# A change to a kernel

A Trainium2 kernel in Tile. Each change is traced through the code before it is run; then its result is given, and at the end why.

## The inputs

From the reference program:

~~~python
kernel_name = 'mk_macaron_d1_jaxref_r4_a65c74'
~~~

The reference program's inputs, by name, type and shape:

~~~text
L0_attn_x: float32 [8, 1024, 256]
L0_attn_gamma_h: float32 [256]
L0_attn_wq_h: float32 [256, 512]
L0_attn_wkv_h: float32 [256, 1024]
L0_attn_wo_h: float32 [512, 256]
L0_attn_ln_g: float32 [256]
L0_attn_ln_b: float32 [256]
L0_attn_wqkv_l: float32 [256, 1536]
L0_attn_wo_l: float32 [512, 256]
L0_attn_rt_q: float32 [256]
L0_attn_rt_kv: float32 [256]
L0_ffn_router_w: float32 [256, 8]
L0_ffn_router_b: float32 [8]
L0_ffn_W1: float32 [8, 256, 128]
L0_ffn_b1: float32 [8, 128]
L0_ffn_W2: float32 [8, 128, 256]
L0_ffn_b2: float32 [8, 256]
~~~

## The kernel

This version passes the check below. Parts that the changes do not touch are left out, as marked.

~~~python
from contextlib import ExitStack
import concourse.bass as bass
import concourse.tile as tile
from concourse import mybir
from concourse.bass import ts
from concourse.masks import make_identity
from concourse._compat import with_exitstack
F32 = mybir.dt.float32
F32R = mybir.dt.float32r
BF16 = mybir.dt.bfloat16
I32 = mybir.dt.int32
AF = mybir.ActivationFunctionType
ALU = mybir.AluOpType
AX = mybir.AxisListType
PSUM = bass.MemoryType.PSUM
DRAM = bass.MemoryType.DRAM
SP = mybir.EngineType.SP
SYNC = mybir.DependencyInfo(mybir.DependencyClass.Sync, mybir.DependencyReason.DATA)
P = 128
B, N, D = 8, 1024, 256
NT = N // P
KD = D // P
E, FE = 8, 128
H, DH, W = 8, 64, 64
INNER = H * DH
NP_ = H // 2
NSEL = 256
HALF = 512
NB = 2 * NT + E - 1
EPS = 1e-5
NEG = -3.0e38
@with_exitstack
def macaron(
    ctx: ExitStack,
    tc: tile.TileContext,
# ... lines 36 to 51 left out
):
    nc = tc.nc
    ve, ac, po, pe = nc.vector, nc.scalar, nc.gpsimd, nc.tensor
    cons = ctx.enter_context(tc.tile_pool(name="cons", bufs=1))
    dram = ctx.enter_context(tc.tile_pool(name="dram", bufs=1, space=DRAM))
    def const(shape, name, dt=F32):
        return cons.tile(shape, dt, tag=name, name=name)
    def load(pool, src, name):
        t = pool.tile(list(src.shape), F32, tag=name, name=name)
        nc.scalar.dma_start(out=t, in_=src)
        return t
# ... lines 63 to 65 left out
    ident = const([P, P], "ident")
# ... lines 67 to 69 left out
    before = const([P, P], "before", BF16)
# ... lines 71 to 75 left out
    after = const([P, P], "after", BF16)
# ... lines 77 to 88 left out
    )
    def iota(shape, name, pattern, base, chan, dt=F32):
        t = const(shape, name, dt)
        po.iota(
            t, pattern=pattern, base=base, channel_multiplier=chan,
            allow_small_or_imprecise_dtypes=True,
        )
        return t
# ... lines 97 to 105 left out
    x1d = [dram.tile([N, D + 1], F32, tag=f"x1d{b}", name=f"x1d{b}") for b in range(B)]
    hrd = [dram.tile([N, D], F32, tag=f"hrd{b}", name=f"hrd{b}") for b in range(B)]
    xg = [dram.tile([NB * P, D], F32, tag=f"xg{i}", name=f"xg{i}") for i in range(2)]
    yg = [dram.tile([NB * P, D], F32, tag=f"yg{i}", name=f"yg{i}") for i in range(2)]
    b2hl = const([2 * E, D], "b2hl", F32R)
    mv2 = const([P, B, NT, 2], "mv2")
    rs2 = const([P, B, NT], "rs2")
    def split(dst_hi, dst_lo, src):
        ve.tensor_copy(dst_hi, src)
        ve.tensor_tensor(dst_lo, src, dst_hi, op=ALU.subtract)
    with tc.tile_pool(name="init", bufs=1) as ip:
        zero = ip.tile([P, 4, D], F32, tag="zero", name="zero")
        po.memset(zero, 0.0)
        for g in xg:
            for b in range(0, NB, 4):
                n = min(4, NB - b)
                nc.sync.dma_start(
                    out=g[b * P : (b + n) * P, :].rearrange("(t p) d -> p t d", p=P),
                    in_=zero[:, :n, :],
                )
        b2_sb = ip.tile([2 * E, D], F32, tag="b2_sb", name="b2_sb")
        for i in range(2):
            nc.scalar.dma_start(out=b2_sb[i * E : (i + 1) * E, :], in_=b2)
        b2h = ip.tile([2 * E, D], F32R, tag="b2h", name="b2h")
        b2l = ip.tile([2 * E, D], F32R, tag="b2l", name="b2l")
        split(b2h, b2l, b2_sb)
        nc.sync.dma_start(out=b2hl.bitcast(F32)[:E, :], in_=b2h.bitcast(F32)[:E, :])
        nc.sync.dma_start(out=b2hl.bitcast(F32)[E:, :], in_=b2l.bitcast(F32)[E:, :])
    def stats(pool, src, mv, rstd, n):
        st = pool.tile([P, NT, 6], F32, tag="st", name=f"st_{n}", bufs=2)
        vs = pool.tile([P, NT], F32, tag="vs", name=f"vs_{n}", bufs=2)
        for t in range(NT):
            ve.bn_stats(st[:, t, :], src[:, t, :])
            ve.bn_aggr(mv[:, t, :], st[:, t, :])
        ve.tensor_scalar_add(vs, mv[:, :, 1], EPS)
        po.tensor_tensor(rstd, vs, mhalf, op=ALU.pow)
    def normalise(dst, src, mv, rstd, t):
        ve.tensor_scalar(
            dst, src, mv[:, t, 0:1], rstd[:, t : t + 1], op0=ALU.subtract, op1=ALU.mult
        )
    def small(pool, shape, name, n, dt=F32, bufs=1):
        return pool.tile(shape, dt, tag=name, name=f"{name}_{n}", bufs=bufs)
    def ffn(sp, pp, h, par, n):
        def bank(name):
            return pp.tile([P, HALF], F32, tag="f", name=f"{name}_{n}")
        mv = small(sp, [P, NT, 2], "mv", n, bufs=2)
        rstd = small(sp, [P, NT], "rstd", n, bufs=2)
        stats(sp, h, mv, rstd, n)
        y = small(sp, [P, NT, D], "y", n)
        for t in range(NT):
            normalise(y[:, t, :], h[:, t, :], mv, rstd, t)
        lg = small(sp, [P, NT, E], "lg", n)
        for hf in range(2):
            yT = small(sp, [P, KD, HALF], "yT", f"{n}_{hf}")
            for k in range(KD):
                pt = bank(f"pt{hf}{k}")
                for i in range(4):
                    pe.transpose(pt[:, ts(i, P)], y[:, 4 * hf + i, ts(k, P)], ident)
                ac.copy(yT[:, k, :], pt)
            pl = bank(f"pl{hf}")
            for i in range(4):
                for k in range(KD):
# ... lines 168 to 176 left out
            )
        def over_e(a):
            return a.unsqueeze(2).to_broadcast([P, NT, E])
        oh = small(sp, [P, 2, NT, E], "oh", n)
# ... lines 181 to 190 left out
            ve.tensor_tensor(key, cur, over_e(top[:, k, :]), op=ALU.is_equal)
            ve.tensor_tensor(
                key, key, first.unsqueeze(1).to_broadcast([P, NT, E]), op=ALU.mult
            )
            ve.tensor_reduce(kmx, key, axis=AX.X, op=ALU.max)
            ve.tensor_tensor(oh[:, k], key, over_e(kmx), op=ALU.is_equal)
        gt = small(sp, [P, 2, NT], "gt", n)
        rr = small(sp, [P, NT], "rr", n)
        ve.tensor_tensor(rr, top[:, 1, :], top[:, 0, :], op=ALU.subtract)
        ac.activation(rr, rr, AF.Exp)
        den = small(sp, [P, NT], "den", n)
        ve.tensor_scalar(den, rr, 1.0, 2.0, op0=ALU.add, op1=ALU.mult)
        ve.reciprocal(gt[:, 0, :], den)
        ve.tensor_tensor(gt[:, 1, :], gt[:, 0, :], rr, op=ALU.mult)
        mask = small(sp, [P, NT, E], "mask", n, BF16)
        ve.tensor_tensor(mask, oh[:, 0], oh[:, 1], op=ALU.add)
        pc = bank("pc")[:, : (NT + 1) * E].rearrange("p (t e) -> p t e", e=E)
        pe.matmul(pc[:, :NT, :], before, mask, start=True, stop=False, skip_group_check=True)
        for t in range(NT):
            pe.matmul(
                pc[:, t + 1 :, :], ones,
                mask[:, t : t + 1, :].to_broadcast([P, NT - t, E]),
# ... lines 213 to 229 left out
            op0=ALU.mult, op1=ALU.add,
        )
        for k in range(2):
            ve.tensor_tensor(oh[:, k], oh[:, k], pos, op=ALU.mult)
        sl = small(sp, [P, 2, NT], "sl", n)
        ve.tensor_reduce(sl, oh, axis=AX.X, op=ALU.add)
        slot = small(sp, [P, 2, NT], "slot", n, I32, bufs=2)
        ve.tensor_copy(slot, sl)
        ve.tensor_tensor(nb, nb, off, op=ALU.add)
        ebc = small(sp, [1, NB, E], "ebc", n)
        ve.tensor_tensor(
            ebc, blk[0:1].unsqueeze(2).to_broadcast([1, NB, E]),
            nb[0:1].unsqueeze(1).to_broadcast([1, NB, E]), op=ALU.is_ge,
        )
        ebf = small(sp, [1, NB], "ebf", n)
        ve.tensor_reduce(ebf, ebc, axis=AX.X, op=ALU.add)
        eb = small(sp, [1, NB], "eb", n, I32, bufs=2)
        ve.tensor_scalar_min(eb, ebf, float(E - 1))
        ends = small(sp, [P, 2, 2, E], "ends", n)
        for i in range(2):
# ... lines 250 to 260 left out
        hotb = small(sp, [2 * E, NB], "hotb", n, F32R, bufs=2)
        ve.scalar_tensor_tensor(
            hotb, blk[: 2 * E], col[:, 0:1], hotf, op0=ALU.is_ge, op1=ALU.mult
        )
        scat = []
        for t in range(NT):
            for k in range(2):
                i = po.indirect_dma_start(
                    out=xg[par][:, :],
                    out_offset=bass.IndirectOffsetOnAxis(ap=slot[:, k, t : t + 1], axis=0),
                    in_=y[:, t, :],
                    in_offset=None,
                ).ins
                if scat:
                    tc.declare_no_dep(i, group=f"scat_{n}", reason="slots are distinct")
                tc.add_to_no_dep_group(f"scat_{n}", i)
                scat.append(i)
        def weights(src, q0, nq, width):
            t = small(sp, [P, 4, KD * FE + 1], "rec", f"{n}_{q0}_{width}", bufs=3)
            for i in range(nq):
                e = nc.values_load(
                    eb[0:1, q0 + i : q0 + i + 1], engines=(SP,), min_val=0, max_val=E - 1,
                    skip_runtime_bounds_check_because="at most E - 1",
                )
                nc.sync.dma_start(
                    out=t[:, i, :width],
                    in_=src[bass.ds(e, 1)].rearrange("a p c -> p (a c)"),
                )
            return t
        def slots(d, q0, nq):
            return d[q0 * P : (q0 + nq) * P, :].rearrange("(t p) d -> p t d", p=P)
        act = small(sp, [P, NB, P], "act", n)
        for q0 in range(0, NB, 4):
            nq = min(4, NB - q0)
            xr = small(sp, [P, 4, D], "xr", f"{n}_{q0}", bufs=2)
            ld = nc.sync.dma_start(out=xr[:, :nq, :], in_=slots(xg[par], q0, nq)).ins
            for i in scat:
                tc.add_manual_dep(ld, i.name, SYNC, reason="rows in their slots")
            r1 = weights(wrec1, q0, nq, KD * FE + 1)
            ph = bank(f"ph{q0}").rearrange("p (i f) -> p i f", i=4)
            for i0 in range(0, nq, 2):
                ni = min(2, nq - i0)
                pt = bank(f"px{q0}{i0}").rearrange("p (i k s) -> p i k s", i=2, k=KD)
                xT = small(sp, [P, 2, KD, P], "xT", f"{n}_{q0}_{i0}", bufs=2)
                for i in range(ni):
                    for k in range(KD):
                        pe.transpose(pt[:, i, k, :], xr[:, i0 + i, ts(k, P)], ident)
                ac.copy(xT[:, :ni], pt[:, :ni])
                for i in range(ni):
                    for k in range(KD):
                        pe.matmul(
                            ph[:, i0 + i, :], r1[:, i0 + i, ts(k, FE)], xT[:, i, k, :],
                            start=(k == 0), stop=(k == KD - 1),
                        )
# ... lines 315 to 319 left out
        for q0 in range(0, NB, 4):
            nq = min(4, NB - q0)
            r2 = weights(wrec2, q0, nq, D)
            for i0 in range(0, nq, 2):
                ni = min(2, nq - i0)
                py = bank(f"py{q0}{i0}").rearrange("p (i d) -> p i d", i=2)
                for i in range(ni):
                    b = q0 + i0 + i
                    pe.matmul(
                        py[:, i, :], act[:, b, :], r2[:, i0 + i, :D], start=True, stop=False
                    )
                    pe.matmul(
                        py[:, i, :], hotb[:, b : b + 1].to_broadcast([2 * E, P]), b2hl,
                        start=False, stop=True,
                    )
                yr = small(sp, [P, 2, D], "yr", f"{n}_{q0}_{i0}", bufs=2)
                ac.copy(yr[:, :ni, :], py[:, :ni, :])
                nc.sync.dma_start(out=slots(yg[par], q0 + i0, ni), in_=yr[:, :ni, :])
        for t in range(NT):
            for k in range(2):
                r = small(sp, [P, D], "row", f"{n}_{t}_{k}", bufs=4)
                po.indirect_dma_start(
                    out=r,
                    out_offset=None,
                    in_=yg[par][:, :],
                    in_offset=bass.IndirectOffsetOnAxis(ap=slot[:, k, t : t + 1], axis=0),
                )
                ve.scalar_tensor_tensor(
                    h[:, t, :], r, gt[:, k, t : t + 1], h[:, t, :],
                    op0=ALU.mult, op1=ALU.add,
                )
    def softmax(sp, sim, width, a, n):
        m = sim.shape[1]
        nmax = small(sp, [P, 2], "nmax", n, bufs=3)[:, :m]
        ve.tensor_reduce(nmax, sim, axis=AX.X, op=ALU.max, negate=True)
        asum = small(sp, [P, 2], "asum", n, bufs=3)[:, :m]
        for i in range(m):
            ac.activation(
                a[:, i, :width], sim[:, i, :], AF.Exp, bias=nmax[:, i : i + 1],
                accum_out=asum[:, i : i + 1],
            )
        ve.reciprocal(asum, asum)
        po.tensor_tensor(
            a[:, :, :width], a[:, :, :width],
            asum.unsqueeze(2).to_broadcast([P, m, width]), op=ALU.mult,
        )
    def halves(dst_hi, dst_lo, src):
        ac.copy(dst_hi, src)
        ve.tensor_tensor(dst_lo, src, dst_hi, op=ALU.subtract)
    def fold(sp, dst, pav, width, n):
        tmp = small(sp, [DH, HALF], "tmp", n, bufs=2)
        ac.copy(tmp[:, :width], pav[DH:P, :width])
        ve.tensor_tensor(dst, pav[0:DH, :width], tmp[:, :width], op=ALU.add)
    def heavy(sp, pp, wts, sc, b):
        n = f"h{b}"
        wq_sb, wkv_sb, woh_sb, gam16 = wts
        def bank(name):
            return pp.tile([P, HALF], F32, tag="g", name=f"{name}_{n}")
        ps = bank("ps")
        pe.transpose(ps[: 2 * NT, :P], sc.rearrange("p r t -> p (r t)"), ident)
        scT = small(sp, [2 * NT, P], "scT", n)
        ac.copy(scT, ps[: 2 * NT, :P])
        sd = dram.tile([2 * NT, P], F32, tag="sd", name=f"sd_{n}", bufs=2)
        nc.sync.dma_start(out=sd, in_=scT)
        rows = small(sp, [P, 2, N], "rows", n)
        nc.sync.dma_start(
            out=rows.rearrange("p r i -> p (r i)"),
            in_=sd.rearrange("a b -> (a b)").partition_broadcast(P),
        )
        prk = bank("prk")[:, : 2 * NT].rearrange("p (r t) -> p r t", r=2)
        ve.memset(prk, 0.0)
        for r in range(2):
# ... lines 392 to 419 left out
        for r in range(2):
            for t in range(NT):
                hot = small(sp, [P, NSEL], "hot", f"{n}_{r}_{t}", BF16, bufs=3)
                ve.tensor_scalar(hot, iota_s, rank[:, r, t : t + 1], None, op0=ALU.is_equal)
                for jc in range(2):
                    pe.matmul(
                        pid[:, r, jc, :], hot[:, ts(jc, P)], tok[:, t, :],
                        start=False, stop=False, skip_group_check=True,
                    )
        idf = small(sp, [P, 2, 2], "idf", n)
        ve.tensor_reduce(idf, pid, axis=AX.X, op=ALU.add)
        idx = small(sp, [P, 2, 2], "idx", n, I32, bufs=2)
        ve.tensor_copy(idx, idf)
        zT = small(sp, [P, 2, KD, NSEL], "zT", n)
        for r in range(2):
            pz = bank(f"pz{r}").rearrange("p (k j) -> p k j", k=KD)
            for jc in range(2):
                xs = small(sp, [P, D + 1], "xs", f"{n}_{r}_{jc}", bufs=4)
                po.indirect_dma_start(
                    out=xs,
                    out_offset=None,
                    in_=x1d[b][:, :],
                    in_offset=bass.IndirectOffsetOnAxis(ap=idx[:, r, jc : jc + 1], axis=0),
                )
                xn = small(sp, [P, D], "xn", f"{n}_{r}_{jc}", bufs=2)
                ve.tensor_scalar_mul(xn, xs[:, :D], xs[:, D : D + 1])
                for k in range(KD):
                    pe.transpose(pz[:, k, ts(jc, P)], xn[:, ts(k, P)], ident)
            for k in range(KD):
                ve.tensor_scalar_mul(zT[:, r, k, :], pz[:, k, :], gam16[:, k : k + 1])
# ... lines 450 to 465 left out
        for jc in range(2):
            pv = bank(f"pv{jc}")
            for k in range(KD):
                pe.matmul(
                    pv, zT[:, 1, k, ts(jc, P)], wkv_sb[:, k, INNER:],
                    start=(k == 0), stop=(k == KD - 1),
                )
            halves(
                hv[:, jc, :, :DH], hv[:, jc, :, DH:], pv.rearrange("p (h d) -> p h d", h=H)
            )
        hoT = small(sp, [P, NP_, NSEL], "hoT", n)
        for p in range(NP_):
            for j in range(2):
                m = f"{n}_{p}_{j}"
                r = slice(j * DH, (j + 1) * DH)
                sim = pp.tile([P, 2, NSEL], F32, tag="sim", name=f"sim_{m}")
                for qt in range(2):
                    pe.matmul(
                        sim[:, qt, :], hq[r, p, ts(qt, P)], hk[r, p, :], start=True, stop=True
                    )
                a = small(sp, [P, 2, NSEL], "a", m, bufs=2)
                softmax(sp, sim, NSEL, a, m)
                pa = pp.tile([P, 2, NSEL], F32, tag="pa", name=f"pa_{m}")
                for kc in range(2):
                    for qt in range(2):
                        pe.transpose(pa[:, kc, ts(qt, P)], a[:, qt, ts(kc, P)], ident)
                ah = small(sp, [P, 2, NSEL], "ah", m, F32R, bufs=2)
                al = small(sp, [P, 2, NSEL], "al", m, F32R, bufs=2)
                halves(ah, al, pa)
                pav = bank(f"pav{p}{j}")[:, :NSEL]
                i = 0
                for kc in range(2):
                    for half in (ah, al):
                        pe.matmul(
                            pav, hv[:, kc, 2 * p + j, :], half[:, kc, :],
                            start=(i == 0), stop=(i == 3),
                        )
                        i += 1
                fold(sp, hoT[r, p, :], pav, NSEL, m)
        for qt in range(2):
            pho = bank(f"pho{qt}")
            for p in range(NP_):
                pe.matmul(
                    pho[:, :D], hoT[:, p, ts(qt, P)], woh_sb[:, p, :],
                    start=(p == 0), stop=(p == NP_ - 1),
                )
            ho = small(sp, [P, D], "ho", f"{n}_{qt}", bufs=2)
            ac.copy(ho, pho[:, :D])
            po.indirect_dma_start(
                out=hrd[b][:, :],
                out_offset=bass.IndirectOffsetOnAxis(ap=idx[:, 0, qt : qt + 1], axis=0),
                in_=ho,
                in_offset=None,
                compute_op=ALU.add,
            )
    def tiles(d):
        return d.rearrange("(t p) d -> p t d", p=P)
    def pass1(ctx):
        wp = ctx.enter_context(tc.tile_pool(name="w1", bufs=1))
        hp = ctx.enter_context(tc.tile_pool(name="h1", bufs=2))
        sp = ctx.enter_context(tc.tile_pool(name="s1", bufs=1))
        pf = ctx.enter_context(tc.tile_pool(name="pf1", bufs=2, space=PSUM))
        pp = ctx.enter_context(tc.tile_pool(name="pp1", bufs=2, space=PSUM))
        def load_h(b):
            h = hp.tile([P, NT, D], F32, tag="h", name=f"h{b}")
            nc.sync.dma_start(out=h, in_=tiles(x[b]))
            return h
        h_next = load_h(0)
        rt_sb = wp.tile([P, 2, D], F32, tag="rt_sb", name="rt_sb")
        nc.scalar.dma_start(out=rt_sb, in_=rt.partition_broadcast(P))
        gam16 = load(wp, gamma_h, "gam")
        ve.tensor_scalar_mul(gam16, gam16, D**0.5)
        wts = (load(wp, wq_h, "wq"), load(wp, wkv_h, "wkv"), load(wp, wo_h, "woh"), gam16)
        for b in range(B):
            h = h_next
            if b + 1 < B:
                h_next = load_h(b + 1)
            ffn(sp, pf, h, b % 2, f"f{b}")
            nc.sync.dma_start(out=tiles(hrd[b]), in_=h)
            mv = small(sp, [P, NT, 2], "mva", b, bufs=2)
            rstd = small(sp, [P, NT], "rsa", b, bufs=2)
            stats(sp, h, mv, rstd, f"a{b}")
            x1 = small(sp, [P, NT, D + 1], "x1", b)
            sc = small(sp, [P, 2, NT], "sc", b, bufs=2)
            for t in range(NT):
                normalise(x1[:, t, :D], h[:, t, :], mv, rstd, t)
                for r in range(2):
                    junk = small(sp, [P, D], "junk", f"{b}_{t}_{r}", bufs=2)
                    ve.scalar_tensor_tensor(
                        junk, x1[:, t, :D], 1.0, rt_sb[:, r, :],
                        op0=ALU.mult, op1=ALU.mult, accum_out=sc[:, r, t : t + 1],
                    )
            stats(sp, x1[:, :, :D], mv2[:, b], rs2[:, b], f"b{b}")
            n2 = small(sp, [P, NT], "n2", b)
            ve.tensor_tensor(n2, mv2[:, b, :, 0], mv2[:, b, :, 0], op=ALU.mult)
            ve.tensor_tensor(n2, n2, mv2[:, b, :, 1], op=ALU.add)
            ve.tensor_scalar(n2, n2, float(D), 1e-24, op0=ALU.mult, op1=ALU.max)
            po.tensor_tensor(x1[:, :, D], n2, mhalf, op=ALU.pow)
            nc.sync.dma_start(out=tiles(x1d[b]), in_=x1)
            heavy(sp, pp, wts, sc, b)
    def pass2(ctx):
        wp = ctx.enter_context(tc.tile_pool(name="w2", bufs=1))
        hp = ctx.enter_context(tc.tile_pool(name="h2", bufs=2))
        sp = ctx.enter_context(tc.tile_pool(name="s2", bufs=1))
        pf = ctx.enter_context(tc.tile_pool(name="pf2", bufs=2, space=PSUM))
        pp = ctx.enter_context(tc.tile_pool(name="pp2", bufs=2, space=PSUM))
        lng_sb = load(wp, ln_g, "lng_sb")
        lnb_sb = load(wp, ln_b, "lnb_sb")
        wol_sb = load(wp, wo_l, "wol_sb")
        wh = wp.tile([P, KD, 3 * INNER], F32R, tag="wh", name="wh")
        wl = wp.tile([P, KD, 3 * INNER], F32R, tag="wl", name="wl")
        for k in range(KD):
            for i in range(3):
                t = hp.tile([P, NT, D], F32, tag="h", name=f"wld{k}{i}")
                t = t.rearrange("p t d -> p (t d)")[:, :INNER]
                nc.scalar.dma_start(out=t, in_=wqkv_l[:, k, ts(i, INNER)])
                split(wh[:, k, ts(i, INNER)], wl[:, k, ts(i, INNER)], t)
        qd = wp.tile([P, 2 * NT, 2 * W], F32, tag="qd", name="qd")
        po.memset(qd, 0.0)
        NA = 4
        ab = [wp.tile([P, 512], F32, tag=f"ab{i}", name=f"ab{i}") for i in range(NA)]
        for a in ab:
            po.memset(a[:, 192:256], 0.0)
        NR = 4
        rh = wp.tile([P, NR, 4, 2 * W], F32R, tag="rh", name="rh")
        rl = wp.tile([P, NR, 4, 2 * W], F32R, tag="rl", name="rl")
        rhf = rh.rearrange("p c s q -> p (c s) q")
        rlf = rl.rearrange("p c s q -> p (c s) q")
        def bank(name):
            return pf.tile([P, HALF], F32, tag="f", name=name)
        for b in range(B):
            n = f"l{b}"
            xh = small(sp, [P, KD, N], "xh", n, F32R)
            xl = small(sp, [P, KD, N], "xl", n, F32R)
            for hf in range(2):
                pt = [bank(f"pt_{n}_{hf}_{k}") for k in range(KD)]
                for i in range(4):
                    t = 4 * hf + i
                    xt = small(sp, [P, D], "xt", f"{n}_{t}", bufs=3)
                    nc.sync.dma_start(out=xt, in_=x1d[b][ts(t, P), :D])
                    normalise(xt, xt, mv2[:, b], rs2[:, b], t)
                    for k in range(KD):
                        pe.transpose(pt[k][:, ts(i, P)], xt[:, ts(k, P)], ident)
                for k in range(KD):
                    xf = small(sp, [P, HALF], "xf", f"{n}_{hf}_{k}", bufs=2)
                    ac.activation(
                        xf, pt[k], AF.Identity, bias=lnb_sb[:, k : k + 1],
                        scale=lng_sb[:, k : k + 1],
                    )
                    split(xh[:, k, ts(hf, HALF)], xl[:, k, ts(hf, HALF)], xf)
            def project(pt, w0, wn, t0, tn, tokens_out):
                i = 0
                for k in range(KD):
                    for wx, xx in ((wh, xh), (wl, xh), (wh, xl)):
                        w_ = wx[:, k, w0 : w0 + wn]
                        x_ = xx[:, k, t0 : t0 + tn]
                        l, r = (x_, w_) if tokens_out else (w_, x_)
                        pe.matmul(pt, l, r, start=(i == 0), stop=(i == 3 * KD - 1))
                        i += 1
            loT = small(sp, [P, NP_, N], "loT", n)
            for p in range(NP_):
# ... lines 627 to 640 left out
                for hf in range(2):
# ... lines 642 to 646 left out
                    for j in range(2):
# ... lines 648 to 652 left out
                        )
                def scores(out, w, k0, kn):
                    pe.matmul(out, qd[:, w, :], kT[:, k0 : k0 + kn], start=True, stop=True)
                pav = {}
                def times_v(c):
                    for j in range(2):
                        for w0, wn in (
                            ((0, 3),) if c == 0 else
                            ((5, 3), (8, 1)) if c == 3 else
                            ((7, 1), (8, 3)) if c == 4 else
                            ((13, 3),) if c == 7 else ((2 * c - 1, 4),)
                        ):
                            hf = w0 // NT
                            opens = (c, w0) in ((0, 0), (3, 8))
                            closes = (c, w0) in ((4, 7), (7, 13))
                            if opens:
                                pav[j, hf] = pp.tile(
                                    [P, HALF], F32, tag="pav", name=f"pav_{n}_{p}_{j}_{hf}"
                                )
                            dst = pav[j, hf][:, (w0 - NT * hf) * W : (w0 - NT * hf + wn) * W]
                            s0 = w0 - (2 * c - 1)
                            for i, half in enumerate((rh, rl)):
                                pe.matmul(
                                    dst,
                                    v[:, c, 2 * (p % 2) + j, :],
                                    half[:, c % NR, s0 : s0 + wn, j * W : (j + 1) * W],
                                    start=(opens and i == 0),
                                    stop=(closes and i == 1),
                                    skip_group_check=True,
                                )
                            if closes:
                                fold(
                                    sp, loT[j * DH : (j + 1) * DH, p, ts(hf, HALF)],
                                    pav[j, hf], HALF, f"{n}_{p}_{j}_{hf}",
                                )
                def edge(w, c, slot):
                    m = f"{n}_{p}_e{w}"
                    sim = pp.tile([P, 1, P], F32, tag="sim", name=f"sim_{m}")
                    scores(sim[:, 0, :], w, c * P, P)
                    a = small(sp, [P, 1, P], "ae", m, bufs=2)
                    softmax(sp, sim, P, a, m)
                    pa = pp.tile([P, P], F32, tag="pa", name=f"pa_{m}")
                    pe.transpose(pa, a[:, 0, :], ident)
                    halves(rh[:, c % NR, slot, :], rl[:, c % NR, slot, :], pa)
                edge(0, 0, 1)
                for c in range(1, NT):
                    m = f"{n}_{p}_{c}"
                    sim = pp.tile([P, 2, 3 * W], F32, tag="sim", name=f"sim_{m}")
                    for i in range(2):
                        w = 2 * c - 1 + i
                        scores(sim[:, i, :], w, (w - 1) * W, 3 * W)
                    a = ab[(p * (NT - 1) + c - 1) % NA]
                    softmax(sp, sim, 3 * W, a.rearrange("p (i k) -> p i k", i=2), m)
                    pa = pp.tile([P, 4, P], F32, tag="pa", name=f"pa_{m}")
                    for i, k0 in enumerate((0, 3 * W, 2 * W, 5 * W)):
                        pe.transpose(pa[:, i, :], a[:, k0 : k0 + P], ident)
                    q = 4 * ((c - 1) % NR) + 2
                    if c % NR:
                        halves(rhf[:, q : q + 4, :], rlf[:, q : q + 4, :], pa)
                    else:
                        halves(rhf[:, q : q + 2, :], rlf[:, q : q + 2, :], pa[:, 0:2, :])
                        halves(rhf[:, 0:2, :], rlf[:, 0:2, :], pa[:, 2:4, :])
                    times_v(c - 1)
                edge(2 * NT - 1, NT - 1, 2)
                times_v(NT - 1)
            h = hp.tile([P, NT, D], F32, tag="h", name=f"g{b}")
            for t in range(NT):
                hr = small(sp, [P, D], "hr", f"{n}_{t}", bufs=3)
                nc.sync.dma_start(out=hr, in_=hrd[b][ts(t, P), :])
                pw = bank(f"pw_{n}_{t}")
                for p in range(NP_):
                    pe.matmul(
                        pw[:, :D], loT[:, p, ts(t, P)], wol_sb[:, p, :],
                        start=(p == 0), stop=(p == NP_ - 1),
                    )
                ve.tensor_tensor(h[:, t, :], pw[:, :D], hr, op=ALU.add)
            ffn(sp, pf, h, b % 2, f"g{b}")
            nc.sync.dma_start(out=tiles(out[b]), in_=h)
    for one_pass in (pass1, pass2):
        with ExitStack() as c:
            one_pass(c)
def kernel(**inputs):
    import numpy as np
    import concourse.bacc as bacc
    from concourse.bass_utils import run_bass_kernel_spmd
    def rows(a):
        a = np.asarray(a)
        return a.reshape(-1, P, a.shape[-1]).transpose(1, 0, 2)
    def column(a):
        return np.asarray(a).reshape(-1, P).T
    at = {k[len("L0_attn_") :]: v for k, v in inputs.items() if k.startswith("L0_attn_")}
    ff = {k[len("L0_ffn_") :]: v for k, v in inputs.items() if k.startswith("L0_ffn_")}
    w1 = np.asarray(ff["W1"]).reshape(E, KD, P, FE).transpose(0, 2, 1, 3)
# ... lines 746 to 766 left out
    for name, a in given.items():
        a = np.ascontiguousarray(a)
        arrays[f"in_{name}"] = a
        args.append(
            nc.dram_tensor(f"in_{name}", a.shape, mybir.dt.from_np(a.dtype), kind="ExternalInput").ap()
        )
    args.append(nc.dram_tensor("out_x", (B, N, D), F32, kind="ExternalOutput").ap())
    with tile.TileContext(nc) as tc:
        macaron(tc, *args)
    r = run_bass_kernel_spmd(nc, [arrays], core_ids=[0])
    return r.results[0]["out_x"]
~~~

## The check

Each version is built for the chip and then run in the instruction-level simulator with its race detector on. The run must end, and the outputs must be finite and agree with the reference within bounds. A version can fail by a data race, a semaphore race, a deadlock, NaN or inf, wrong values, a read of memory that it has not written, or a refusal by the build. The simulator fills memory that was never written with NaN and refuses most reads of bytes that still belong to an earlier tile. Tile gives a tile its slot at its first write; tiles of one tag take their slots in the order in which the code first writes them, while other ready work may be reordered; a deadlock over slots is found when the kernel is built.

## Change 1, to the kernel above

~~~diff
--- before.py
+++ after.py
@@ -131,9 +131,13 @@
         split(b2h, b2l, b2_sb)
         nc.sync.dma_start(out=b2hl.bitcast(F32)[:E, :], in_=b2h.bitcast(F32)[:E, :])
         nc.sync.dma_start(out=b2hl.bitcast(F32)[E:, :], in_=b2l.bitcast(F32)[E:, :])
-    def stats(pool, src, mv, rstd, n):
-        st = pool.tile([P, NT, 6], F32, tag="st", name=f"st_{n}", bufs=2)
-        vs = pool.tile([P, NT], F32, tag="vs", name=f"vs_{n}", bufs=2)
+    def small(pool, shape, name, n, dt=F32, bufs=1):
+        return pool.tile(shape, dt, tag=name, name=f"{name}_{n}", bufs=bufs)
+    def tiles(d):
+        return d.rearrange("(t p) d -> p t d", p=P)
+    def stats(pool, src, mv, rstd, kind, n):
+        st = small(pool, [P, NT, 6], f"st{kind}", n)
+        vs = small(pool, [P, NT], f"vs{kind}", n)
         for t in range(NT):
             ve.bn_stats(st[:, t, :], src[:, t, :])
             ve.bn_aggr(mv[:, t, :], st[:, t, :])
@@ -143,14 +147,12 @@
         ve.tensor_scalar(
             dst, src, mv[:, t, 0:1], rstd[:, t : t + 1], op0=ALU.subtract, op1=ALU.mult
         )
-    def small(pool, shape, name, n, dt=F32, bufs=1):
-        return pool.tile(shape, dt, tag=name, name=f"{name}_{n}", bufs=bufs)
-    def ffn(sp, pp, h, par, n):
+    def dispatch(sp, pp, h, par, n):
         def bank(name):
-            return pp.tile([P, HALF], F32, tag="f", name=f"{name}_{n}")
+            return pp.tile([P, HALF], F32, tag="r", name=f"{name}_{n}")
         mv = small(sp, [P, NT, 2], "mv", n, bufs=2)
         rstd = small(sp, [P, NT], "rstd", n, bufs=2)
-        stats(sp, h, mv, rstd, n)
+        stats(sp, h, mv, rstd, "f", n)
         y = small(sp, [P, NT, D], "y", n)
         for t in range(NT):
             normalise(y[:, t, :], h[:, t, :], mv, rstd, t)
@@ -194,7 +196,7 @@
             )
             ve.tensor_reduce(kmx, key, axis=AX.X, op=ALU.max)
             ve.tensor_tensor(oh[:, k], key, over_e(kmx), op=ALU.is_equal)
-        gt = small(sp, [P, 2, NT], "gt", n)
+        gt = small(sp, [P, 2, NT], "gt", n, bufs=3)
         rr = small(sp, [P, NT], "rr", n)
         ve.tensor_tensor(rr, top[:, 1, :], top[:, 0, :], op=ALU.subtract)
         ac.activation(rr, rr, AF.Exp)
@@ -233,7 +235,7 @@
             ve.tensor_tensor(oh[:, k], oh[:, k], pos, op=ALU.mult)
         sl = small(sp, [P, 2, NT], "sl", n)
         ve.tensor_reduce(sl, oh, axis=AX.X, op=ALU.add)
-        slot = small(sp, [P, 2, NT], "slot", n, I32, bufs=2)
+        slot = small(sp, [P, 2, NT], "slot", n, I32, bufs=3)
         ve.tensor_copy(slot, sl)
         ve.tensor_tensor(nb, nb, off, op=ALU.add)
         ebc = small(sp, [1, NB, E], "ebc", n)
@@ -275,6 +277,11 @@
                     tc.declare_no_dep(i, group=f"scat_{n}", reason="slots are distinct")
                 tc.add_to_no_dep_group(f"scat_{n}", i)
                 scat.append(i)
+        return dict(h=h, par=par, n=n, scat=scat, eb=eb, hotb=hotb, slot=slot, gt=gt)
+    def experts(sp, pp, f):
+        par, n, scat, eb, hotb = (f[k] for k in ("par", "n", "scat", "eb", "hotb"))
+        def bank(name):
+            return pp.tile([P, HALF], F32, tag="f", name=f"{name}_{n}")
         def weights(src, q0, nq, width):
             t = small(sp, [P, 4, KD * FE + 1], "rec", f"{n}_{q0}_{width}", bufs=3)
             for i in range(nq):
@@ -335,6 +342,8 @@
                 yr = small(sp, [P, 2, D], "yr", f"{n}_{q0}_{i0}", bufs=2)
                 ac.copy(yr[:, :ni, :], py[:, :ni, :])
                 nc.sync.dma_start(out=slots(yg[par], q0 + i0, ni), in_=yr[:, :ni, :])
+    def combine(sp, f):
+        h, par, n, slot, gt = (f[k] for k in ("h", "par", "n", "slot", "gt"))
         for t in range(NT):
             for k in range(2):
                 r = small(sp, [P, D], "row", f"{n}_{t}_{k}", bufs=4)
@@ -370,11 +379,10 @@
         tmp = small(sp, [DH, HALF], "tmp", n, bufs=2)
         ac.copy(tmp[:, :width], pav[DH:P, :width])
         ve.tensor_tensor(dst, pav[0:DH, :width], tmp[:, :width], op=ALU.add)
-    def heavy(sp, pp, wts, sc, b):
-        n = f"h{b}"
-        wq_sb, wkv_sb, woh_sb, gam16 = wts
+    def choose(sp, pp, sc, b):
+        n = f"c{b}"
         def bank(name):
-            return pp.tile([P, HALF], F32, tag="g", name=f"{name}_{n}")
+            return pp.tile([P, HALF], F32, tag="r", name=f"{name}_{n}")
         ps = bank("ps")
         pe.transpose(ps[: 2 * NT, :P], sc.rearrange("p r t -> p (r t)"), ident)
         scT = small(sp, [2 * NT, P], "scT", n)
@@ -430,6 +438,12 @@
         ve.tensor_reduce(idf, pid, axis=AX.X, op=ALU.add)
         idx = small(sp, [P, 2, 2], "idx", n, I32, bufs=2)
         ve.tensor_copy(idx, idf)
+        return idx
+    def heavy(sp, p1, p2, wts, idx, b):
+        n = f"h{b}"
+        wq_sb, wkv_sb, woh_sb, gam16 = wts
+        def bank(name):
+            return p2.tile([P, HALF], F32, tag="g", name=f"{name}_{n}")
         zT = small(sp, [P, 2, KD, NSEL], "zT", n)
         for r in range(2):
             pz = bank(f"pz{r}").rearrange("p (k j) -> p k j", k=KD)
@@ -478,14 +492,14 @@
             for j in range(2):
                 m = f"{n}_{p}_{j}"
                 r = slice(j * DH, (j + 1) * DH)
-                sim = pp.tile([P, 2, NSEL], F32, tag="sim", name=f"sim_{m}")
+                sim = p2.tile([P, 2, NSEL], F32, tag="sim", name=f"sim_{m}")
                 for qt in range(2):
                     pe.matmul(
                         sim[:, qt, :], hq[r, p, ts(qt, P)], hk[r, p, :], start=True, stop=True
                     )
                 a = small(sp, [P, 2, NSEL], "a", m, bufs=2)
                 softmax(sp, sim, NSEL, a, m)
-                pa = pp.tile([P, 2, NSEL], F32, tag="pa", name=f"pa_{m}")
+                pa = p1.tile([P, 2, NSEL], F32, tag="pa", name=f"pa_{m}")
                 for kc in range(2):
                     for qt in range(2):
                         pe.transpose(pa[:, kc, ts(qt, P)], a[:, qt, ts(kc, P)], ident)
@@ -518,33 +532,25 @@
                 in_offset=None,
                 compute_op=ALU.add,
             )
-    def tiles(d):
-        return d.rearrange("(t p) d -> p t d", p=P)
+    def pool(ctx, name, bufs=1, space=None):
+        kw = {} if space is None else {"space": space}
+        return ctx.enter_context(tc.tile_pool(name=name, bufs=bufs, **kw))
     def pass1(ctx):
-        wp = ctx.enter_context(tc.tile_pool(name="w1", bufs=1))
-        hp = ctx.enter_context(tc.tile_pool(name="h1", bufs=2))
-        sp = ctx.enter_context(tc.tile_pool(name="s1", bufs=1))
-        pf = ctx.enter_context(tc.tile_pool(name="pf1", bufs=2, space=PSUM))
-        pp = ctx.enter_context(tc.tile_pool(name="pp1", bufs=2, space=PSUM))
-        def load_h(b):
-            h = hp.tile([P, NT, D], F32, tag="h", name=f"h{b}")
-            nc.sync.dma_start(out=h, in_=tiles(x[b]))
-            return h
-        h_next = load_h(0)
+        wp = pool(ctx, "w1")
+        hp = pool(ctx, "h1", 4)
+        sp = pool(ctx, "s1")
+        p1 = pool(ctx, "pa1", 1, PSUM)
+        p2 = pool(ctx, "pb1", 2, PSUM)
         rt_sb = wp.tile([P, 2, D], F32, tag="rt_sb", name="rt_sb")
         nc.scalar.dma_start(out=rt_sb, in_=rt.partition_broadcast(P))
         gam16 = load(wp, gamma_h, "gam")
         ve.tensor_scalar_mul(gam16, gam16, D**0.5)
         wts = (load(wp, wq_h, "wq"), load(wp, wkv_h, "wkv"), load(wp, wo_h, "woh"), gam16)
-        for b in range(B):
-            h = h_next
-            if b + 1 < B:
-                h_next = load_h(b + 1)
-            ffn(sp, pf, h, b % 2, f"f{b}")
+        def norms(h, b):
             nc.sync.dma_start(out=tiles(hrd[b]), in_=h)
-            mv = small(sp, [P, NT, 2], "mva", b, bufs=2)
-            rstd = small(sp, [P, NT], "rsa", b, bufs=2)
-            stats(sp, h, mv, rstd, f"a{b}")
+            mv = small(sp, [P, NT, 2], "mva", b)
+            rstd = small(sp, [P, NT], "rsa", b)
+            stats(sp, h, mv, rstd, "a", b)
             x1 = small(sp, [P, NT, D + 1], "x1", b)
             sc = small(sp, [P, 2, NT], "sc", b, bufs=2)
             for t in range(NT):
@@ -555,20 +561,35 @@
                         junk, x1[:, t, :D], 1.0, rt_sb[:, r, :],
                         op0=ALU.mult, op1=ALU.mult, accum_out=sc[:, r, t : t + 1],
                     )
-            stats(sp, x1[:, :, :D], mv2[:, b], rs2[:, b], f"b{b}")
+            stats(sp, x1[:, :, :D], mv2[:, b], rs2[:, b], "b", b)
             n2 = small(sp, [P, NT], "n2", b)
             ve.tensor_tensor(n2, mv2[:, b, :, 0], mv2[:, b, :, 0], op=ALU.mult)
             ve.tensor_tensor(n2, n2, mv2[:, b, :, 1], op=ALU.add)
             ve.tensor_scalar(n2, n2, float(D), 1e-24, op0=ALU.mult, op1=ALU.max)
             po.tensor_tensor(x1[:, :, D], n2, mhalf, op=ALU.pow)
             nc.sync.dma_start(out=tiles(x1d[b]), in_=x1)
-            heavy(sp, pp, wts, sc, b)
+            return sc
+        f, sc, idx = {}, {}, {}
+        for i in range(B + 4):
+            if 0 <= i - 4 < B:
+                heavy(sp, p1, p2, wts, idx[i - 4], i - 4)
+            if 0 <= i - 3 < B:
+                idx[i - 3] = choose(sp, p1, sc[i - 3], i - 3)
+            if 0 <= i - 2 < B:
+                combine(sp, f[i - 2])
+                sc[i - 2] = norms(f[i - 2]["h"], i - 2)
+            if 0 <= i - 1 < B:
+                experts(sp, p2, f[i - 1])
+            if i < B:
+                h = hp.tile([P, NT, D], F32, tag="h", name=f"h{i}")
+                nc.sync.dma_start(out=h, in_=tiles(x[i]))
+                f[i] = dispatch(sp, p1, h, i % 2, f"f{i}")
     def pass2(ctx):
-        wp = ctx.enter_context(tc.tile_pool(name="w2", bufs=1))
-        hp = ctx.enter_context(tc.tile_pool(name="h2", bufs=2))
-        sp = ctx.enter_context(tc.tile_pool(name="s2", bufs=1))
-        pf = ctx.enter_context(tc.tile_pool(name="pf2", bufs=2, space=PSUM))
-        pp = ctx.enter_context(tc.tile_pool(name="pp2", bufs=2, space=PSUM))
+        wp = pool(ctx, "w2")
+        hp = pool(ctx, "h2", 2)
+        sp = pool(ctx, "s2")
+        p1 = pool(ctx, "pa2", 1, PSUM)
+        p2 = pool(ctx, "pb2", 2, PSUM)
         lng_sb = load(wp, ln_g, "lng_sb")
         lnb_sb = load(wp, ln_b, "lnb_sb")
         wol_sb = load(wp, wo_l, "wol_sb")
@@ -592,8 +613,8 @@
         rhf = rh.rearrange("p c s q -> p (c s) q")
         rlf = rl.rearrange("p c s q -> p (c s) q")
         def bank(name):
-            return pf.tile([P, HALF], F32, tag="f", name=name)
-        for b in range(B):
+            return p1.tile([P, HALF], F32, tag="q", name=name)
+        def light(b):
             n = f"l{b}"
             xh = small(sp, [P, KD, N], "xh", n, F32R)
             xl = small(sp, [P, KD, N], "xl", n, F32R)
@@ -666,7 +687,7 @@
                             opens = (c, w0) in ((0, 0), (3, 8))
                             closes = (c, w0) in ((4, 7), (7, 13))
                             if opens:
-                                pav[j, hf] = pp.tile(
+                                pav[j, hf] = p2.tile(
                                     [P, HALF], F32, tag="pav", name=f"pav_{n}_{p}_{j}_{hf}"
                                 )
                             dst = pav[j, hf][:, (w0 - NT * hf) * W : (w0 - NT * hf + wn) * W]
@@ -687,23 +708,23 @@
                                 )
                 def edge(w, c, slot):
                     m = f"{n}_{p}_e{w}"
-                    sim = pp.tile([P, 1, P], F32, tag="sim", name=f"sim_{m}")
+                    sim = p2.tile([P, 1, P], F32, tag="sim", name=f"sim_{m}")
                     scores(sim[:, 0, :], w, c * P, P)
                     a = small(sp, [P, 1, P], "ae", m, bufs=2)
                     softmax(sp, sim, P, a, m)
-                    pa = pp.tile([P, P], F32, tag="pa", name=f"pa_{m}")
+                    pa = p1.tile([P, P], F32, tag="pa", name=f"pa_{m}")
                     pe.transpose(pa, a[:, 0, :], ident)
                     halves(rh[:, c % NR, slot, :], rl[:, c % NR, slot, :], pa)
                 edge(0, 0, 1)
                 for c in range(1, NT):
                     m = f"{n}_{p}_{c}"
-                    sim = pp.tile([P, 2, 3 * W], F32, tag="sim", name=f"sim_{m}")
+                    sim = p2.tile([P, 2, 3 * W], F32, tag="sim", name=f"sim_{m}")
                     for i in range(2):
                         w = 2 * c - 1 + i
                         scores(sim[:, i, :], w, (w - 1) * W, 3 * W)
                     a = ab[(p * (NT - 1) + c - 1) % NA]
                     softmax(sp, sim, 3 * W, a.rearrange("p (i k) -> p i k", i=2), m)
-                    pa = pp.tile([P, 4, P], F32, tag="pa", name=f"pa_{m}")
+                    pa = p1.tile([P, 4, P], F32, tag="pa", name=f"pa_{m}")
                     for i, k0 in enumerate((0, 3 * W, 2 * W, 5 * W)):
                         pe.transpose(pa[:, i, :], a[:, k0 : k0 + P], ident)
                     q = 4 * ((c - 1) % NR) + 2
@@ -726,8 +747,16 @@
                         start=(p == 0), stop=(p == NP_ - 1),
                     )
                 ve.tensor_tensor(h[:, t, :], pw[:, :D], hr, op=ALU.add)
-            ffn(sp, pf, h, b % 2, f"g{b}")
-            nc.sync.dma_start(out=tiles(out[b]), in_=h)
+            return h
+        f = {}
+        for i in range(B + 1):
+            if i:
+                experts(sp, p1, f[i - 1])
+                combine(sp, f[i - 1])
+                nc.sync.dma_start(out=tiles(out[i - 1]), in_=f[i - 1]["h"])
+            if i < B:
+                h = light(i)
+                f[i] = dispatch(sp, p1, h, i % 2, f"g{i}")
     for one_pass in (pass1, pass2):
         with ExitStack() as c:
             one_pass(c)
@@ -771,7 +800,7 @@
             nc.dram_tensor(f"in_{name}", a.shape, mybir.dt.from_np(a.dtype), kind="ExternalInput").ap()
         )
     args.append(nc.dram_tensor("out_x", (B, N, D), F32, kind="ExternalOutput").ap())
-    with tile.TileContext(nc) as tc:
+    with tile.TileContext(nc, schedule_with_timeline_sim=True) as tc:
         macaron(tc, *args)
     r = run_bass_kernel_spmd(nc, [arrays], core_ids=[0])
     return r.results[0]["out_x"]
~~~

### Trace

1. The diff, hunk by hunk.
   - `small` and `tiles` move up. `stats` takes `kind`, so its tags become `stf/sta/stb` and `vsf/vsa/vsb`, with `bufs` 1 instead of 2.
   - `ffn` is cut into `dispatch` (PSUM tag `r`), `experts` (tag `f`) and `combine` (no PSUM). `gt` and `slot` go to `bufs=3`; `eb` and `hotb` stay at 2.
   - `heavy` is cut into `choose` (tag `r`) and `heavy` (tags `g`, `sim` from `p2`, `pa` from `p1`).
   - `pass1`: pools `h1` with 4 slots, `pa1` with 1 PSUM slot per tag, `pb1` with 2. Five stages are issued oldest first over `B + 4` trips. `mva` and `rsa` go to 1 slot.
   - `pass2`: `pa2` has 1 PSUM slot per tag, `pb2` has 2. `bank` in the attention becomes `p1`, tag `q`; `pav` and `sim` are on `p2`; `pa` is on `p1`; `experts` and `dispatch` get `p1`.
   - `TileContext` gets `schedule_with_timeline_sim=True`; the printed lines do not show what it alters.

2. PSUM space. The Trainium skill's PSUM page gives 8 banks of 2 KiB per partition. In `pass1`, `p1` carries `r` and `pa` at one slot (2 banks), and `p2` carries `f`, `g` and `sim` at two (6 banks): 8. In `pass2`, `p1` carries `q`, `pa`, `r`, `f` (4) and `p2` carries `sim`, `pav` (4): 8. The largest printed tiles, `[P, HALF]` and `[P, 4, P]` fp32, are 2048 bytes, exactly one bank. Space for these tags closes.

3. SBUF. `h1` grows from 2 to 4 slots of 8*256*4 = 8192 bytes, adding 16384 bytes per partition in `pass1`. The total cannot be formed, because tiles and constants are left out.

4. Lifetimes across the `pass1` stages. At trip i=2, `combine` takes f[0], `experts` takes f[1], `dispatch` makes f[2].
   - `slot` and `gt` for 0, 1 and 2 have three slots.
   - `eb` and `hotb`: f[0] was consumed by `experts` at trip 1, so f[1] and f[2] fit two slots.
   - `h`: blocks 0, 1, 2 within four slots.
   - `xg[par]`: `experts` reads `xg[1]` while `dispatch` scatters into `xg[0]`. At trip 2, `yg[0]` is gathered and `yg[1]` is written.
   - At trip 4, `heavy` 0 uses `idx[0]` before `choose` 1 makes `idx[1]`; two slots suffice. `sc[1]` is read by `choose` before `norms` makes `sc[2]`.
   - The last trip, i=11, runs only `heavy` 7 with `idx[7]` from trip 10.
   These close on order and count.

5. PSUM tag `r` in `pass1`. In `dispatch`, each `pt` takes four transposes and is emptied by `ac.copy(yT[:, k, :], pt)` before the next `bank`, so one slot is enough there. `pl`, `pc` and the middle of `choose` are partly left out and stay unjudged.

6. PSUM in `experts` in `pass1`. Tag `f` has two slots. First writes go px0, `ph`, px2. px0 is copied to `xT` and freed, `ph` stays open in one slot, and px2 takes the other. This closes for two slots.

7. The first `pass2` place: the input transposes of `light`. The lines are `pt = [bank(f"pt_{n}_{hf}_{k}") for k in range(KD)]`, KD=2, with `bank` now `p1.tile([P, HALF], F32, tag="q", name=name)` and `p1 = pool(ctx, "pa2", 1, PSUM)`. So pt[0] and pt[1] share a single slot. Before, the pool had two slots. Question: can the two be taken in turn?
   - At i=0, xt0 is loaded, normalised, and `pe.transpose(pt[k]...)` is issued for k=0 and k=1. The k=0 write gives pt[0] the slot; pt[1]'s first write must wait for pt[0]'s release.
   - pt[0] is released only after `ac.activation(xf, pt[k], ...)` for k=0, which reads all 512 columns and so needs the k=0 transposes of i=0, 1, 2 and 3.
   - Reordering lets the k=0 transposes of i=1 and i=2 go ahead of the blocked k=1 ones, if their inputs are present.
   - The inputs are `xt = small(sp, [P, D], "xt", ..., bufs=3)`: xt0, xt1, xt2 occupy all three slots. xt3 needs xt0's slot, which is freed only after xt0's k=1 transpose.

8. The resulting chain at block 0, hf=0: xt3's DMA waits for the release of xt0; that waits for `pe.transpose` of xt0 into pt[1]; that waits for the one `q` slot; that waits for the k=0 activation; that waits for the i=3, k=0 transpose; that waits for xt3. The chain closes on itself. No reordering opens it, since pt[1] cannot take the slot before pt[0] (first writes follow code order), and the tiles of `xt` are likewise taken in order. With the one `q` slot, four `xt` slots would be needed just to pass this point.

9. Second place, `experts(sp, p1, f[i - 1])` in `pass2`, tag `f`, one slot. NB = 2*8+8-1 = 23, so at q0=0 nq=4 and i0 runs over 0 and 2. px0 is written, copied and freed. `ph` is then first written by the i0=0 matmuls and holds the slot. px2 needs that slot, but `ph` must still receive the i0=2 matmuls, whose `xT` comes from px2. This is a second cycle at trip i=1, independent of `xt`. With nq=3 at q0=20, i0=2 also occurs, so each group has it.

10. Remaining `pass2` places. `pw` uses tag `q` one tile at a time and is read by `ve.tensor_tensor(h[:, t, :], pw[:, :D], hr, ...)` before the next one, so it closes. `pav` keeps two slots; at c=3 with j=0, half 1 opens while half 0 is open. The same two-slot count and order stood in the version that passes, and the change leaves it at two, so it adds nothing here. `pa` with one slot is read by `halves` before the next `pa`, so it closes. `py` in `experts` is emptied by `ac.copy` each time. `h2` with two slots holds f[i-1]'s `h` and the new one, enough.

11. Weighing. Two cycles over PSUM slots are present on every schedule: the `q` slot with the three `xt` slots in `light`, and the `f` slot with `ph` and px2 in `experts`. The first is met at the first block of `pass2`. Both are slot waits, found when the kernel is built, before any values exist. SBUF space is the only unformed total and remains a lesser possibility. The forecast is a deadlock.

Verdict before the run: it deadlocks (chance of passing: 2 in 100).

### Result

The version deadlocked.

~~~text
DeadlockException: Deadlock detected!
Tile xt_l0_3_11788 (needed by I-11789, InstDMACopy from kernel.py::626) is waiting for a slot of tag 'xt' of pool 's2' (bufs=3); all of that tag's slots are held by xt_l0_0_11773, xt_l0_1_11778, xt_l0_2_11783.
Tile pt_l0_0_1_11772 (needed by I-11777, InstMatmult from kernel.py::629) is waiting for a slot of tag 'q' of pool 'pa2' (bufs=1); all of that tag's slots are held by pt_l0_0_0_11771.
Tile hr_l0_3_12931 (needed by I-12932, InstDMACopy from kernel.py::742) is waiting for a slot of tag 'hr' of pool 's2' (bufs=3); all of that tag's slots are held by hr_l0_0_12907, hr_l0_1_12915, hr_l0_2_12923.
If the tiles on a line above must be live at the same time, raise bufs= for their tag or give some of them another tag.
  line 803, in kernel: with tile.TileContext(nc, schedule_with_timeline_sim=True) as tc:
~~~

## Trying a fix

Steps 7 and 8 found the reported cycle: `xt_l0_3` and `pt_l0_0_1` are its two waits; `hr_l0_3` merely queues behind. Step 9's `ph` cycle is next. Both need two slots; putting `q` and `f` on one two-slot tag supplies them without a ninth PSUM bank.

~~~diff
--- before.py
+++ after.py
@@ -282,5 +282,5 @@
         par, n, scat, eb, hotb = (f[k] for k in ("par", "n", "scat", "eb", "hotb"))
         def bank(name):
-            return pp.tile([P, HALF], F32, tag="f", name=f"{name}_{n}")
+            return pp.tile([P, HALF], F32, tag="f", name=f"{name}_{n}", bufs=2)
         def weights(src, q0, nq, width):
             t = small(sp, [P, 4, KD * FE + 1], "rec", f"{n}_{q0}_{width}", bufs=3)
@@ -614,5 +614,5 @@
         rlf = rl.rearrange("p c s q -> p (c s) q")
         def bank(name):
-            return p1.tile([P, HALF], F32, tag="q", name=name)
+            return p1.tile([P, HALF], F32, tag="f", name=name, bufs=2)
         def light(b):
             n = f"l{b}"
~~~

`pt[0]` and `pt[1]` can be open together, and so can `ph` and px2. In `pass2` the banks are `f` 2, `pa` 1, `r` 1, `sim` 2, `pav` 2: eight still. `light` and `experts` now share an order of first writes, as in the passing kernel. The left-out projections likely need at most two banks. The remaining risk is a later fault, such as one-slot `r` or `pa` in `pass2`, or a race hidden by the failed build. Chance of passing: 83 in 100.

The patched version passed the check.

The run confirms that the patched version builds and computes correctly in the simulator; it was not run on a chip. The patch cures the fault and keeps the stage split, but gives up the separate tags of `light` and `experts`, whose first writes now queue in one order. "Both need two slots" is too strong: a fourth `xt` slot would also open the first cycle. Neither hunk was tested alone, and the projections' two banks were a guess at left-out lines.

## Why change 1 failed

A tile waits for a free slot of its tag, as the message states, and tiles of one tag take their slots in code order, as the check's description says. Before the change, `pf2` had `bufs=2` and served both `light` and the whole of `ffn` under tag `f`, so two `pt` tiles, or `ph` and a px tile, could be open together.

On a chip. The build stops while the instructions are being ordered, so no program exists and nothing reaches a chip.

The trace in hindsight. The forecast was right, and steps 7 and 8 decided it. Step 10's "half 1 opens while half 0 is open" holds only in code order: at c=3 `pav[0, 0]` and `pav[1, 0]` hold both slots, so `pav[0, 1]` takes one only after a half 0 is closed by its c=4 matmuls, which do not wait for half 1 and can go ahead of it. Step 9's cycle is sound from the code, but the message does not name it and no run tested it alone. The patched version settles step 3's space doubt, since it adds no SBUF, and step 5's doubt about the one `r` slot, which it leaves as it was.

To carry over. When a change cuts a tag's slots or moves tiles to a smaller pool, count how many tiles of that tag are open at once, and check whether releasing the first needs work that waits for the second, either directly or through the slots of another tag.
